# A change to a kernel

A Trainium2 kernel in Tile for eight cores. Each change is traced through the code before it is run; then its result is given, and at the end why.

## The inputs

From the reference program:

~~~python
kernel_name = 'mk_flamingo_gated_d1_seqx_r8_9386bf'
~~~

The reference program's inputs, by name, type and shape, before any split over the cores:

~~~text
x: bfloat16 [64, 64, 256]
ctx_1024: bfloat16 [64, 64, 128]
g_xattn: bfloat16 [1]
g_ffn: bfloat16 [1]
L0_xattn_Wq: bfloat16 [256, 256]
L0_xattn_bq: bfloat16 [256]
L0_xattn_Wk: bfloat16 [128, 256]
L0_xattn_bk: bfloat16 [256]
L0_xattn_Wv: bfloat16 [128, 256]
L0_xattn_bv: bfloat16 [256]
L0_xattn_Wkv_dca: bfloat16 [128, 512]
L0_xattn_bkv_dca: bfloat16 [512]
L0_xattn_qn_w: bfloat16 [16]
L0_xattn_qn_b: bfloat16 [16]
L0_xattn_kn_w: bfloat16 [16]
L0_xattn_kn_b: bfloat16 [16]
L0_xattn_kn_dca_w: bfloat16 [16]
L0_xattn_kn_dca_b: bfloat16 [16]
L0_xattn_Wo: bfloat16 [256, 256]
L0_xattn_bo: bfloat16 [256]
L0_ffn_gate_weight: bfloat16 [8, 256]
L0_ffn_w_gate: bfloat16 [8, 176, 256]
L0_ffn_w_up: bfloat16 [8, 176, 256]
L0_ffn_w_down: bfloat16 [8, 256, 176]
L0_ffn_sw_gate: bfloat16 [352, 256]
L0_ffn_sw_up: bfloat16 [352, 256]
L0_ffn_sw_down: bfloat16 [256, 352]
~~~

## The kernel

This version passes the check below. Lines that stand in the diff are not repeated here, as marked.

~~~python
import numpy as np
import ml_dtypes
from concourse import mybir
BF = mybir.dt.bfloat16
F32 = mybir.dt.float32
I32 = mybir.dt.int32
ACT = mybir.ActivationFunctionType
OP = mybir.AluOpType
AX = mybir.AxisListType
CORES = ("core_a", "core_b", "hbm")
WSZ = 880 + 512
def input_shard_spec():
    return {
        "x": (CORES, None, None),
        "ctx_1024": (CORES, None, None),
        "L0_ffn_w_gate": (CORES, None, None),
        "L0_ffn_w_up": (CORES, None, None),
        "L0_ffn_w_down": (CORES, None, None),
        "L0_ffn_sw_gate": (CORES, None),
        "L0_ffn_sw_up": (CORES, None),
        "L0_ffn_sw_down": (None, CORES),
    }
def _bf(a):
    return np.ascontiguousarray(a.astype(np.float32)).astype(ml_dtypes.bfloat16)
def _consts():
    ident = np.eye(128)
    j = np.arange(128) % 64
    ind = np.zeros((128, 128))
    ind[0] = j < 48
    ind[1] = j >= 48
    ones = np.zeros((128, 128))
    ones[0] = 1.0
    mask = np.stack([j < 48, j >= 48], 1).astype(np.float32)
    p = np.arange(128)
    tab = np.zeros((128, 10))
    tab[:, 0], tab[:, 1] = 1.0, 0.25
    for par in range(2):
        on = ((p // 16) % 2 == par).astype(np.float32)
        for i, sc in enumerate([4.0, 1.0, 4.0, 1.0]):
            tab[:, 2 + 4 * par + i] = sc * on
    pack = np.concatenate([ind, ones, mask, tab], 1)
    neg = np.zeros((2, 16, 2, 16, 2, 64))
    keys = np.arange(64)
    for ih in range(2):
        for jj in range(16):
            for w in range(2):
                neg[ih, jj, w, jj, ih, (keys >= 48) == (w == 1)] = -1.0
    return _bf(ident), _bf(pack), _bf(neg.reshape(64, 2048))
def kernel(tc, ins, outs):
    nc = tc.nc
    out = outs[0]
    x, ctx = ins["x"], ins["ctx_1024"]
    W = {k[3:]: v for k, v in ins.items() if k.startswith("L0_")}
    c_id, c_pk, c_ng = _consts()
    d_id = nc.inline_tensor(c_id, name="kident")
    d_pk = nc.inline_tensor(c_pk, name="kpack")
    d_ng = nc.inline_tensor(c_ng, name="kneg")
    cw_dram = nc.dram_tensor("cw_scratch", [2, 2048], BF)
    with (
        tc.sbuf_pool(name="wp", bufs=1) as wp,
        tc.sbuf_pool(name="ap", bufs=1) as ap,
        tc.sbuf_pool(name="sp", bufs=2) as sp,
        tc.psum_pool(name="pm", bufs=1) as pm,
    ):
        def a2():
            return pm.tile([128, 2, 512], F32, name="a2", tag="a2", bufs=3)
        def tpt():
            return pm.tile([128, 1024], BF, name="tp", tag="tp", bufs=1)
        def tpf():
            return pm.tile([128, 512], F32, name="tpf", tag="tp", bufs=1)
        def act_():
            return pm.tile([128, 1024], BF, name="ac", tag="ac", bufs=1)
        def acf():
            return pm.tile([128, 512], F32, name="acf", tag="ac", bufs=1)
        x_sb = ap.tile([128, 4, 256], BF, name="x_sb")
        xr = x[:, :, :].rearrange("(t b) s d -> (b s) t d", b=2)
        c_sb = ap.tile([128, 4, 128], BF, name="c_sb")
        identt = wp.tile([128, 128], BF, name="ident")
        ident = identt[:]
        wkv = wp.tile([128, 2, 512], BF, name="wkv")
# ... lines 81 to 86 stand in the diff
        nc.sync.dma_start(out=wkv[:, 0, 0:256], in_=W["xattn_Wk"][:, :])
        nc.scalar.dma_start(out=wkv[:, 1, :], in_=W["xattn_Wkv_dca"][:, :])
        nc.sync.dma_start(out=wkv[:, 0, 256:512], in_=W["xattn_Wv"][:, :])
# ... lines 90 to 95 stand in the diff
        nc.vector.memset(eps_hd[:], 16e-6)
        ball = wp.tile([128, 16, 3, 16], BF, name="ball")
        nc.vector.memset(ball[:], 0.0)
        bo = wp.tile([128, 256], BF, name="bo")
        nc.vector.memset(bo[:], 0.0)
        ctxm = ap.tile([128, 2, 8, 64], BF, name="ctxm")
        nc.vector.memset(ctxm[:], 0.0)
        nc.gpsimd.dma_start(out=ball[0:1, 0:8, 1:3, :], in_=W["xattn_bk"][:].rearrange("(o h t d) -> o h t d", o=1, h=8, t=2))
        nc.gpsimd.dma_start(out=ball[0:1, 8:16, 1:3, :], in_=W["xattn_bv"][:].rearrange("(o h t d) -> o h t d", o=1, h=8, t=2))
        bd = W["xattn_bkv_dca"][:].rearrange("(o t h d) -> o t h d", o=1, t=2, h=16)
        nc.gpsimd.dma_start(out=ball[1:2, :, 1, :], in_=bd[:, 0, :, :])
        nc.gpsimd.dma_start(out=ball[0:1, :, 0, :], in_=W["xattn_bq"][:].rearrange("(o h d) -> o h d", o=1, h=16))
        nc.gpsimd.dma_start(out=pk[:], in_=d_pk[:, :])
        nc.gpsimd.dma_start(out=ball[1:2, :, 2, :], in_=bd[:, 1, :, :])
        raw = wp.tile([128, 6], BF, name="raw")
# ... lines 111 to 118 stand in the diff
            nc.sync.dma_start(out=wn1[:, m, :], in_=W["ffn_" + a][0, 0:128, :])
            nc.sync.dma_start(out=wn2[0:48, m, :], in_=W["ffn_" + a][0, 128:176, :])
            nc.sync.dma_start(out=wn2[48:92, m, :], in_=W["ffn_" + b][:, :])
        wdn = wp.tile([128, 2, 220], BF, name="wdn")
        nc.sync.dma_start(out=wdn[:, :, 0:176], in_=W["ffn_w_down"][0, :, :].rearrange("(k p) f -> p k f", p=128))
        nc.sync.dma_start(out=wdn[:, :, 176:220], in_=W["ffn_sw_down"][:, :].rearrange("(k p) f -> p k f", p=128))
        gw = wp.tile([8, 256], BF, name="gw")
        nc.sync.dma_start(out=gw[:], in_=W["ffn_gate_weight"][:, :])
        wo = wp.tile([128, 2, 256], BF, name="wo")
        for c in range(2):
            nc.sync.dma_start(out=wo[64 * c:64 * c + 64, :, :], in_=W["xattn_Wo"][128 * c:128 * c + 128, :].rearrange("(k p) n -> p k n", p=64))
        negsel = wp.tile([64, 2048], BF, name="negsel")
        nc.gpsimd.dma_start(out=negsel[:], in_=d_ng[:, :])
        gb = wp.tile([128, 2], BF, name="gb")
        nc.gpsimd.dma_start(out=gb[:, 0:1], in_=ins["g_xattn"][:].partition_broadcast(128))
        nc.gpsimd.dma_start(out=gb[:, 1:2], in_=ins["g_ffn"][:].partition_broadcast(128))
        nc.gpsimd.dma_start(out=bo[0:1, :], in_=W["xattn_bo"][:].rearrange("(o n) -> o n", o=1))
        maxT = ap.tile([64, 4, 64], BF, name="maxT")
        vaug = ap.tile([128, 8, 8, 34], BF, name="vaug")
        mkf = wp.tile([128, 2], F32, name="mkf")
        nc.gpsimd.tensor_copy(out=mkf[:], in_=maskc)
        for i in range(2):
            nc.gpsimd.tensor_copy(
# ... lines 142 to 307 stand in the diff
                for bb in range(2):
                    for i in range(4):
                        b, ih, im = 2 * t + bb, i // 2, i % 2
                        nc.tensor.matmul(
# ... lines 312 to 323 stand in the diff
            for c in range(2):
                for bb in range(2):
                    for par in range(2):
                        for i in range(4):
                            b, ih, im = 2 * t + bb, i // 2, i % 2
                            nc.tensor.matmul(
# ... lines 330 to 350 stand in the diff
                c, im, par = hh // 4, (hh // 2) % 2, hh % 2
                for bb in range(2):
                    for ih in range(2):
                        nc.tensor.matmul(
                            s[64 * bb:64 * bb + 64, ih, hh * 34:hh * 34 + 34],
# ... lines 356 to 361 stand in the diff
            cn = sp.tile([128, 2, 2, 8, 16], BF, name="cn", tag="cn")
            for w in range(2):
                nc.vector.tensor_tensor(
                    out=cn[:, w, :, :, :], in0=v[:, :, :, 16 * w:16 * w + 16],
# ... lines 366 to 372 stand in the diff
                for w in range(2):
                    nc.tensor.matmul(s[:, k * 128:(k + 1) * 128], lhsT=cn[:, w, k, :, :].rearrange("p a b -> p (a b)"), rhs=ident, start=(w == 0), stop=(w == 1))
            nc.scalar.copy(out=ctxT[:, :, t * 128:(t + 1) * 128], in_=s[:, 0:256].rearrange("p (k n) -> p k n", k=2))
            nc.tensor.matmul(s[:, 256:512], lhsT=ones, rhs=bo[:], start=True, stop=False)
            for k in range(2):
                nc.tensor.matmul(s[:, 256:512], lhsT=ctxT[:, k, t * 128:(t + 1) * 128], rhs=wo[:, k, :], start=False, stop=(k == 1))
            nc.vector.scalar_tensor_tensor(out=x1[:, t, :], in0=s[:, 256:512], scalar=tg[:, 0:1], in1=x_sb[:, t, :], op0=OP.mult, op1=OP.add)
        x2T = ap.tile([128, 2, 512], BF, name="x2T")
        xlT = ap.tile([128, 2, 512], BF, name="xlT")
        cwb = ap.tile([128, 2, 8, 256], BF, name="cwb")
        def rsqrt_newton(r, v, eps):
            vh = sp.tile([128, 2], F32, name="vh", tag="vh")
            ve = sp.tile([128, 2], F32, name="ve", tag="ve")
            t = sp.tile([128, 2], F32, name="nt_", tag="nt_")
            nc.vector.tensor_scalar(out=ve[:], in0=v, scalar1=eps, scalar2=None, op0=OP.add)
            nc.vector.tensor_scalar(out=vh[:], in0=ve[:], scalar1=-0.5, scalar2=None, op0=OP.mult)
            nc.vector.tensor_scalar(out=r.bitcast(I32), in0=ve[:].bitcast(I32), scalar1=1, scalar2=None, op0=OP.arith_shift_right)
            nc.vector.tensor_scalar(out=r.bitcast(I32), in0=r.bitcast(I32), scalar1=-1, scalar2=0x5F3759DF, op0=OP.mult, op1=OP.add)
            for _ in range(3):
                nc.vector.tensor_tensor(out=t[:], in0=r, in1=r, op=OP.mult)
                nc.vector.tensor_tensor(out=t[:], in0=t[:], in1=vh[:], op=OP.mult)
# ... lines 394 to 400 stand in the diff
                last_exp.append(nc.scalar.activation(out=rs[:], in_=rs[:], func=ACT.Exp, scale=-0.5))
            else:
                rsqrt_newton(rs[:], mv[:, :, 1], 1e-5)
            ps, pl = tpt(), act_()
            for i in range(2):
                t = 2 * h + i
                xh = sp.tile([128, 256], BF, name="xh", tag="xh")
                nc.vector.tensor_scalar(out=xh[:], in0=x1[:, t, :], scalar1=mv[:, i, 0:1], scalar2=rs[:, i:i + 1], op0=OP.subtract, op1=OP.mult)
                for k in range(2):
                    nc.tensor.transpose(ps[:, k * 256 + i * 128:k * 256 + (i + 1) * 128], xh[:, k * 128:(k + 1) * 128], ident)
                xf = sp.tile([128, 256], F32, name="xf", tag="xf")
                nc.gpsimd.tensor_scalar(out=xf[:], in0=x1[:, t, :], scalar1=mv[:, i, 0:1], scalar2=rs[:, i:i + 1], op0=OP.subtract, op1=OP.mult)
                xl = sp.tile([128, 256], BF, name="xl", tag="xl")
                nc.gpsimd.tensor_tensor(out=xl[:], in0=xf[:], in1=xh[:], op=OP.subtract)
                for k in range(2):
                    nc.tensor.transpose(pl[:, k * 256 + i * 128:k * 256 + (i + 1) * 128], xl[:, k * 128:(k + 1) * 128], ident)
            nc.vector.tensor_copy(out=x2T[:, :, h * 256:(h + 1) * 256], in_=ps[:, 0:512].rearrange("p (k n) -> p k n", k=2))
            nc.scalar.copy(out=xlT[:, :, h * 256:(h + 1) * 256], in_=pl[:, 0:512].rearrange("p (k n) -> p k n", k=2))
        def route(h):
            lg = tpf()
            for i in range(2):
                t = 2 * h + i
                n = 0
                for src in (x2T, xlT):
                    for k in range(2):
                        nc.tensor.matmul(lg[:, i * 8:i * 8 + 8], lhsT=src[:, k, t * 128:(t + 1) * 128], rhs=gwT[:, k, :], start=(n == 0), stop=(n == 3))
                        n += 1
            lgv = lg[:, 0:16].rearrange("p (t e) -> p t e", e=8)
            sh = [128, 2, 8]
            m8 = sp.tile(sh, F32, name="m8", tag="m8")
            for i in range(2):
                nc.vector.max(out=m8[:, i, :], in_=lgv[:, i, :])
            ls = sp.tile(sh, F32, name="ls", tag="ls")
            nc.vector.tensor_tensor(out=ls[:], in0=lgv, in1=m8[:, :, 0:1].broadcast_to(sh), op=OP.subtract)
            mk = sp.tile(sh, F32, name="mk", tag="mk")
            nc.vector.tensor_tensor(out=mk[:], in0=lgv, in1=m8[:, :, 1:2].broadcast_to(sh), op=OP.is_ge)
            th = sp.tile(sh, F32, name="th", tag="th")
            nc.scalar.activation(out=th[:], in_=ls[:], func=ACT.Tanh, scale=0.5)
            den = sp.tile(sh, F32, name="den", tag="den")
            nc.vector.tensor_scalar(out=den[:], in0=th[:], scalar1=-1.0, scalar2=1.0, op0=OP.mult, op1=OP.add)
            nc.vector.reciprocal(out=den[:], in_=den[:])
            ee = sp.tile(sh, F32, name="ee", tag="ee")
            nc.vector.scalar_tensor_tensor(out=ee[:], in0=th[:], scalar=1.0, in1=den[:], op0=OP.add, op1=OP.mult)
            zz = sp.tile([128, 2], F32, name="zz", tag="zz")
            nc.vector.tensor_reduce(out=zz[:], in_=ee[:], axis=AX.X, op=OP.add)
            em = sp.tile(sh, F32, name="em", tag="em")
            nc.vector.tensor_tensor(out=em[:], in0=ee[:], in1=mk[:], op=OP.mult)
            z2 = sp.tile([128, 2], F32, name="z2", tag="z2")
            nc.vector.tensor_reduce(out=z2[:], in_=em[:], axis=AX.X, op=OP.add)
            nc.vector.scalar_tensor_tensor(out=z2[:], in0=zz[:], scalar=1e-20, in1=z2[:], op0=OP.mult, op1=OP.add)
            nc.vector.reciprocal(out=z2[:], in_=z2[:])
            cw = sp.tile(sh, BF, name="cw", tag="cw")
            nc.vector.tensor_tensor(out=cw[:], in0=em[:], in1=z2[:].unsqueeze(2).broadcast_to(sh), op=OP.mult)
            cwp = tpt()
            for i in range(2):
                nc.tensor.transpose(cwp[0:8, i * 128:(i + 1) * 128], cw[:, i, :], ident)
            cwT = sp.tile([8, 256], BF, name="cwT", tag="cwT")
# ... lines 458 to 471 stand in the diff
        route(0)
        ln2(1)
        route(1)
        hT = ap.tile([128, 2, 8, 2, 256], BF, name="hT")
        accs = []
        def gate_up(h, n, ps):
            e0, second = 2 * (n // 2), n % 2
            f, off = (92, 128) if second else (128, 0)
            for m in range(2):
                for j in range(2):
                    for k in range(2):
                        o = (2 * m + k) * 220 + off
                        nc.tensor.matmul(ps[0:f, m, j * 256:(j + 1) * 256], lhsT=every_w[:, e0 + j, o:o + f], rhs=x2T[:, k, h * 256:(h + 1) * 256], start=(k == 0), stop=(k == 1))
            sg = sp.tile([128, 512], BF, name="sg", tag="sg")
            nc.scalar.activation(out=sg[0:f, :], in_=ps[0:f, 0, :], func=ACT.Silu)
            nc.vector.tensor_tensor(out=hT[0:f, h, n, :, :].rearrange("p j n -> p (j n)"), in0=sg[0:f, :], in1=ps[0:f, 1, :], op=OP.mult)
        def down(h, n):
            e0, second = 2 * (n // 2), n % 2
            f, r, off = (92, 48, 1136) if second else (128, 128, 880)
            nc.vector.tensor_tensor(out=hT[0:r, h, n, :, :], in0=hT[0:r, h, n, :, :], in1=cwb[0:r, h, e0:e0 + 2, :], op=OP.mult)
            for j in range(2):
                for i in range(2):
                    nc.tensor.matmul(
                        accs[h][:, i * 256:(i + 1) * 256], lhsT=hT[0:f, h, n, j, i * 128:(i + 1) * 128],
                        rhs=every_w[0:f, e0 + j, off:off + 256], start=(n == 0 and j == 0 and i == 0),
                        stop=(n == 7 and j == 1 and i == 1), skip_group_check=True,
                    )
        mine = ap.tile([128, 4, 256], BF, name="mine")
        every = [ap.tile([128, 8, 512], BF, name=f"every{h}") for h in range(2)]
        ov = out[:, :, :].rearrange("b s d -> (b s) d").rearrange("(r h i p) d -> h p r i d", p=128, i=2, h=2)
        seq = [(h, n) for h in range(2) for n in range(8)]
        plan = {4: 1, 5: 1, 6: 1, 7: 1, 8: 2, 9: 2, 10: 2, 11: 1, 12: 1, 13: 1, 14: 1, 15: 2}
        done = 0
        with tc.collective(replica_groups=[list(range(8))], shared_outs=[e[:] for e in every], sems=2) as cc:
            recvs = cc.sems
            def finish(h):
                for i in range(2):
                    t = 2 * h + i
                    nc.vector.scalar_tensor_tensor(out=mine[:, t, :], in0=accs[h][:, i * 256:(i + 1) * 256], scalar=tg[:, 1:2], in1=x1[:, t, :], op0=OP.mult, op1=OP.add)
                cc.remote_dma_broadcast_einops(every[h][:], mine[:, 2 * h:2 * h + 2, :].rearrange("p t n -> p (t n)"), remote_sem=recvs[h], repeat="R p f -> S p R f")
                cc.wait_inc(recvs[h], 16, acquire=[every[h][:]])
                for i in range(2):
                    (nc.sync if i else nc.scalar).dma_start(out=ov[h][:, :, i, :], in_=every[h][:, :, i * 256:(i + 1) * 256])
            for s, (h, n) in enumerate(seq):
                gate_up(h, n, a2())
                for _ in range(plan.get(s, 0)):
                    dh, dn = seq[done]
                    if dn == 0:
                        accs.append(acf() if dh == 0 else tpf())
                    down(dh, dn)
                    done += 1
                    if dn == 7:
                        finish(dh)
            assert done == 15 or done == 16, done
            while done < 16:
                down(*seq[done])
                done += 1
                if done == 16:
                    finish(1)
~~~

## The check

Each version is built for the chip and then run in the instruction-level simulator with its race detector on. The run must end, and the outputs must be finite and agree with the reference within bounds. A version can fail by a data race, a semaphore race, a deadlock, NaN or inf, wrong values, a read of memory that it has not written, or a refusal by the build. The simulator fills memory that was never written with NaN and refuses most reads of bytes that still belong to an earlier tile. Tile gives a tile its slot at its first write; tiles of one tag take their slots in the order in which the code first writes them, while other ready work may be reordered; a deadlock over slots is found when the kernel is built.

## Change 1, to the kernel above

~~~diff
--- before.py
+++ after.py
@@ -81,6 +81,8 @@
         wq = wp.tile([128, 2, 256], BF, name="wq")
         pk = wp.tile([128, 268], BF, name="pk")
         ind, ones, maskc = pk[:, 0:128], pk[:, 128:256], pk[:, 256:258]
+        loads = tc.manual_schedule(engines={mybir.EngineType.Pool, mybir.EngineType.SP})
+        loads.__enter__()
         nc.sync.dma_start(out=x_sb[:, 0:2, :], in_=xr[:, 0:2, :])
         nc.scalar.dma_start(out=c_sb[:], in_=ctx[:, :, :].rearrange("(t b) s d -> (b s) t d", b=2))
         nc.gpsimd.dma_start(out=identt[:], in_=d_id[:, :])
@@ -90,6 +92,8 @@
         nc.scalar.dma_start(out=wq[:], in_=W["xattn_Wq"][:, :].rearrange("(k p) n -> p k n", p=128))
         nc.scalar.preload_act_table_set("natural_log_exp_and_others")
         nc.sync.dma_start(out=x_sb[:, 2:4, :], in_=xr[:, 2:4, :])
+        warm = wp.tile([128, 512], BF, name="warm")
+        nc.vector.memset(warm[:], 0.0)
         eps_ln = wp.tile([128, 1], F32, name="eps_ln")
         nc.vector.memset(eps_ln[:], 1e-5)
         eps_hd = wp.tile([128, 1], F32, name="eps_hd")
@@ -111,8 +115,6 @@
         for i, n in enumerate(["qn_w", "qn_b", "kn_w", "kn_b", "kn_dca_w", "kn_dca_b"]):
             (nc.sync if i < 3 else nc.gpsimd).dma_start(out=raw[:, i:i + 1], in_=W["xattn_" + n][:].partition_broadcast(8))
         lnc = wp.tile([128, 10], F32, name="lnc")
-        nc.vector.tensor_tensor(out=lnc[:, 0:6], in0=raw[:], in1=pk[:, 258:264], op=OP.mult)
-        nc.vector.tensor_tensor(out=lnc[:, 6:10], in0=raw[:, 2:6], in1=pk[:, 264:268], op=OP.mult)
         wn1 = wp.tile([128, 2, 256], BF, name="wn1")
         wn2 = wp.tile([92, 2, 256], BF, name="wn2")
         for m, (a, b) in enumerate([("w_gate", "sw_gate"), ("w_up", "sw_up")]):
@@ -142,166 +144,181 @@
                 out=vaug[:, :, :, 32 + i].rearrange("p b h -> p (b h)").unsqueeze(2),
                 in_=maskc[:, i:i + 1].unsqueeze(1).broadcast_to([128, 64, 1]),
             )
+        loads.__exit__(None, None, None)
+        xnT = ap.tile([128, 2, 512], BF, name="xnT")
+        kblk = ap.tile([128, 2, 2, 4, 2, 64], BF, name="kblk")
+        qT = ap.tile([128, 2, 512], BF, name="qT")
+        wkc = wp.tile([128, 2, 256], BF, name="wkc")
+        wqc = wp.tile([128, 2, 256], BF, name="wqc")
+        bcs = wp.tile([128, 16, 2], F32, name="bcs")
+        bc = wp.tile([128, 16, 2, 16], BF, name="bc")
+        tg = wp.tile([128, 2], F32, name="tg")
+        mine_w = ap.tile([128, WSZ], BF, name="mine_w")
+        every_w = ap.tile([128, 8, WSZ], BF, name="every_w")
+        gwT = wp.tile([128, 2, 8], BF, name="gwT")
+        hs = {}
         def center(dst, src, n):
-            s = sp.tile([128, 32], F32, name="cs", tag="cs")
-            nc.vector.tensor_reduce(out=s[:, 0:n], in_=src, axis=AX.X, op=OP.add)
+            c = sp.tile([128, 32], F32, name="cs", tag="cs")
+            nc.vector.tensor_reduce(out=c[:, 0:n], in_=src, axis=AX.X, op=OP.add)
             nc.vector.scalar_tensor_tensor(
-                out=dst, in0=s[:, 0:n].unsqueeze(2).broadcast_to([128, n, 16]), scalar=-1.0 / 16,
+                out=dst, in0=c[:, 0:n].unsqueeze(2).broadcast_to([128, n, 16]), scalar=-1.0 / 16,
                 in1=src, op0=OP.mult, op1=OP.add,
             )
-        def ln_stats(src, h, mv):
-            for i in range(2):
-                st = sp.tile([128, 6], F32, name="st", tag="st")
-                nc.vector.bn_stats(out=st[:], in_=src[:, 2 * h + i, :])
-                nc.vector.bn_aggr(out=mv[:, i, :], in_=st[:])
-        xnT = ap.tile([128, 2, 512], BF, name="xnT")
-        def ln1(h):
+        def ln_stats1(src, t, mv):
+            st = sp.tile([128, 6], F32, name="st", tag="st")
+            nc.vector.bn_stats(out=st[:], in_=src[:, t, :])
+            nc.vector.bn_aggr(out=mv[:, t % 2, :], in_=st[:])
+        def warm_up():
+            w = pm.tile([128, 2, 512], F32, name="wps", tag="a2", bufs=3)
+            for i in range(8):
+                nc.tensor.matmul(w[:, 0, :], lhsT=warm[:, 0:128], rhs=warm[:], start=True, stop=True)
+            hs["slotA"] = w
+        def xs(h):
             mv = sp.tile([128, 2, 2], F32, name="mv", tag="mv")
-            ln_stats(x_sb, h, mv)
+            for i in range(2):
+                ln_stats1(x_sb, 2 * h + i, mv)
+            hs["mv", h] = mv
+        def xr(h):
             rs = sp.tile([128, 2], F32, name="rs", tag="rs")
-            nc.scalar.activation(out=rs[:], in_=mv[:, :, 1], func=ACT.Ln, bias=eps_ln[:])
+            nc.scalar.activation(out=rs[:], in_=hs["mv", h][:, :, 1], func=ACT.Ln, bias=eps_ln[:])
             nc.scalar.activation(out=rs[:], in_=rs[:], func=ACT.Exp, scale=-0.5)
-            ps = act_()
-            for i in range(2):
-                xn = sp.tile([128, 256], BF, name="xn", tag="xn")
-                nc.vector.tensor_scalar(out=xn[:], in0=x_sb[:, 2 * h + i, :], scalar1=mv[:, i, 0:1], scalar2=rs[:, i:i + 1], op0=OP.subtract, op1=OP.mult)
+            hs["rs", h] = rs
+        def xn(h):
+            mv, rs = hs["mv", h], hs["rs", h]
+            hs["xnp", h] = ps = act_()
+            for i in range(2):
+                t = sp.tile([128, 256], BF, name="xn", tag="xn")
+                (nc.gpsimd if h else nc.vector).tensor_scalar(out=t[:], in0=x_sb[:, 2 * h + i, :], scalar1=mv[:, i, 0:1], scalar2=rs[:, i:i + 1], op0=OP.subtract, op1=OP.mult)
                 for k in range(2):
-                    nc.tensor.transpose(ps[:, k * 256 + i * 128:k * 256 + (i + 1) * 128], xn[:, k * 128:(k + 1) * 128], ident)
-            nc.scalar.copy(out=xnT[:, :, h * 256:(h + 1) * 256], in_=ps[:, 0:512].rearrange("p (k n) -> p k n", k=2))
-        warm = wp.tile([128, 512], BF, name="warm")
-        nc.vector.memset(warm[:], 0.0)
-        wps = a2()
-        for i in range(9):
-            nc.tensor.matmul(wps[:, 0, :], lhsT=warm[:, 0:128], rhs=warm[:], start=True, stop=True)
-        ln1(0)
-        cps = tpt()
-        for t in range(4):
-            nc.tensor.transpose(cps[:, t * 128:(t + 1) * 128], c_sb[:, t, :], ident)
-        cv = cps[:, 0:512].rearrange("p (b s) -> p b s", s=64)
-        nc.scalar.copy(out=ctxm[:, 0, :, 0:48], in_=cv[:, :, 0:48])
-        nc.scalar.copy(out=ctxm[:, 1, :, 48:64], in_=cv[:, :, 48:64])
-        wkc = wp.tile([128, 2, 256], BF, name="wkc")
-        center(wkc[:, 0, :].rearrange("p (h d) -> p h d", d=16), wkv[:, 0, :].rearrange("p (h t d) -> p h t d", t=2, d=16)[:, :, 0, :], 16)
-        center(wkc[:, 1, :].rearrange("p (h d) -> p h d", d=16), wkv[:, 1, 0:256].rearrange("p (h d) -> p h d", d=16), 16)
-        bcs = wp.tile([128, 16, 2], F32, name="bcs")
-        bc = wp.tile([128, 16, 2, 16], BF, name="bc")
-        nc.vector.tensor_reduce(out=bcs[:], in_=ball[:, :, 0:2, :], axis=AX.X, op=OP.add)
-        nc.vector.scalar_tensor_tensor(
-            out=bc[:].rearrange("p h t d -> p (h t) d"), in0=bcs[:].rearrange("p h t -> p (h t)").unsqueeze(2).broadcast_to([128, 32, 16]),
-            scalar=-1.0 / 16, in1=ball[:, :, 0:2, :], op0=OP.mult, op1=OP.add,
-        )
-        wqc = wp.tile([128, 2, 256], BF, name="wqc")
-        center(wqc[:].rearrange("p k (h d) -> p (k h) d", d=16), wq[:].rearrange("p k (h d) -> p (k h) d", d=16), 32)
-        def head_norm(ps, tag):
-            sq = sp.tile([128, 512], BF, name="sq", tag="sq")
-            nc.scalar.activation(out=sq[:], in_=ps, func=ACT.Square)
-            ss = sp.tile([128, 32], F32, name="ss", tag="ss")
-            nc.vector.tensor_reduce(out=ss[:], in_=sq[:].rearrange("p (h d) -> p h d", d=16), axis=AX.X, op=OP.add)
-            rr = sp.tile([128, 32], F32, name="rr", tag="rr")
-            nc.scalar.activation(out=rr[:], in_=ss[:], func=ACT.Ln, bias=eps_hd[:])
-            nc.scalar.activation(out=rr[:], in_=rr[:], func=ACT.Exp, scale=-0.5)
-            nt = sp.tile([128, 512], BF, name="nt", tag=tag)
-            nc.vector.tensor_tensor(
-                out=nt[:].rearrange("p (h d) -> p h d", d=16), in0=ps.rearrange("p (h d) -> p h d", d=16),
-                in1=rr[:].unsqueeze(2).broadcast_to([128, 32, 16]), op=OP.mult,
+                    nc.tensor.transpose(ps[:, k * 256 + i * 128:k * 256 + (i + 1) * 128], t[:, k * 128:(k + 1) * 128], ident)
+        def xe(h):
+            nc.scalar.copy(out=xnT[:, :, h * 256:(h + 1) * 256], in_=hs["xnp", h][:, 0:512].rearrange("p (k n) -> p k n", k=2))
+        def ct():
+            hs["cps"] = cps = tpt()
+            for t in range(4):
+                nc.tensor.transpose(cps[:, t * 128:(t + 1) * 128], c_sb[:, t, :], ident)
+        def ce():
+            cv = hs["cps"][:, 0:512].rearrange("p (b s) -> p b s", s=64)
+            nc.scalar.copy(out=ctxm[:, 0, :, 0:48], in_=cv[:, :, 0:48])
+            nc.scalar.copy(out=ctxm[:, 1, :, 48:64], in_=cv[:, :, 48:64])
+        def ck():
+            center(wkc[:, 0, :].rearrange("p (h d) -> p h d", d=16), wkv[:, 0, :].rearrange("p (h t d) -> p h t d", t=2, d=16)[:, :, 0, :], 16)
+            center(wkc[:, 1, :].rearrange("p (h d) -> p h d", d=16), wkv[:, 1, 0:256].rearrange("p (h d) -> p h d", d=16), 16)
+        def cq():
+            center(wqc[:].rearrange("p k (h d) -> p (k h) d", d=16), wq[:].rearrange("p k (h d) -> p (k h) d", d=16), 32)
+        def cb(j):
+            nc.vector.tensor_reduce(out=bcs[:, :, j], in_=ball[:, :, j, :], axis=AX.X, op=OP.add)
+            nc.vector.scalar_tensor_tensor(
+                out=bc[:, :, j, :], in0=bcs[:, :, j:j + 1].broadcast_to([128, 16, 16]),
+                scalar=-1.0 / 16, in1=ball[:, :, j, :], op0=OP.mult, op1=OP.add,
             )
-            return nt
-        kblk = ap.tile([128, 2, 2, 4, 2, 64], BF, name="kblk")
-        qT = ap.tile([128, 2, 512], BF, name="qT")
-        def k_part(h, ps, tp):
+        def lnc_cols():
+            nc.vector.tensor_tensor(out=lnc[:, 0:6], in0=raw[:], in1=pk[:, 258:264], op=OP.mult)
+            nc.vector.tensor_tensor(out=lnc[:, 6:10], in0=raw[:, 2:6], in1=pk[:, 264:268], op=OP.mult)
+        def kp(h):
+            ps = hs["k", h] = hs["slotA"][:, 0, :] if h == 0 else tpf()[:]
             for i in range(2):
                 o = ps[:, i * 256:(i + 1) * 256]
                 b0 = 4 * h + 2 * i
                 for w in range(2):
                     nc.tensor.matmul(o, lhsT=ctxm[:, w, b0:b0 + 2, :].rearrange("p b s -> p (b s)"), rhs=wkc[:, w, :], start=(w == 0), stop=False)
                 nc.tensor.matmul(o, lhsT=ind, rhs=bc[:, :, 1, :], start=False, stop=True)
-            nt = head_norm(ps, "ntk")
-            for i in range(2):
-                for c in range(2):
-                    nc.tensor.transpose(tp[:, c * 256 + i * 128:c * 256 + (i + 1) * 128], nt[:, i * 256 + c * 128:i * 256 + (c + 1) * 128], ident)
-            v = tp[:, 0:512].rearrange("p (c b s) -> p (c b) s", c=2, b=4)
-            for par in range(2):
-                o = kblk[:, h, :, :, par, :].rearrange("p c b s -> p (c b) s")
-                for w, (s0, s1) in enumerate([(0, 48), (48, 64)]):
-                    j = 2 + 4 * par + 2 * w
-                    if par:
-                        nc.scalar.activation(out=o[:, :, s0:s1], in_=v[:, :, s0:s1], func=ACT.Identity, scale=lnc[:, j:j + 1], bias=lnc[:, j + 1:j + 2])
-                    else:
-                        nc.vector.tensor_scalar(out=o[:, :, s0:s1], in0=v[:, :, s0:s1], scalar1=lnc[:, j:j + 1], scalar2=lnc[:, j + 1:j + 2], op0=OP.mult, op1=OP.add)
-        def q_part(h, ps, tp):
+        def qp(h):
+            ps = hs["q", h] = hs["slotA"][:, 1, :] if h == 0 else acf()[:]
             for i in range(2):
                 t = 2 * h + i
                 o = ps[:, i * 256:(i + 1) * 256]
                 for k in range(2):
                     nc.tensor.matmul(o, lhsT=xnT[:, k, t * 128:(t + 1) * 128], rhs=wqc[:, k, :], start=(k == 0), stop=False)
                 nc.tensor.matmul(o, lhsT=ones, rhs=bc[:, :, 0, :], start=False, stop=True)
-            nt = head_norm(ps, "ntq")
+        def sq(w, h):
+            hs["sq", w, h] = t = sp.tile([128, 512], BF, name="sq", tag="sq" + w)
+            nc.scalar.activation(out=t[:], in_=hs[w, h], func=ACT.Square)
+        def red(w, h):
+            hs["ss", w, h] = t = sp.tile([128, 32], F32, name="ss", tag="ss" + w)
+            nc.vector.tensor_reduce(out=t[:], in_=hs["sq", w, h][:].rearrange("p (h d) -> p h d", d=16), axis=AX.X, op=OP.add)
+        def rt(w, h):
+            hs["rr", w, h] = t = sp.tile([128, 32], F32, name="rr", tag="rr" + w)
+            nc.scalar.activation(out=t[:], in_=hs["ss", w, h][:], func=ACT.Ln, bias=eps_hd[:])
+            nc.scalar.activation(out=t[:], in_=t[:], func=ACT.Exp, scale=-0.5)
+        def mu(w, h):
+            hs["nt", w, h] = t = sp.tile([128, 512], BF, name="nt", tag="nt" + w)
+            nc.vector.tensor_tensor(
+                out=t[:].rearrange("p (h d) -> p h d", d=16), in0=hs[w, h].rearrange("p (h d) -> p h d", d=16),
+                in1=hs["rr", w, h][:].unsqueeze(2).broadcast_to([128, 32, 16]), op=OP.mult,
+            )
+        def tr(w, h):
+            hs["T", w, h] = tp = tpt() if w == "k" else act_()
+            nt = hs["nt", w, h]
             for i in range(2):
                 for c in range(2):
                     nc.tensor.transpose(tp[:, c * 256 + i * 128:c * 256 + (i + 1) * 128], nt[:, i * 256 + c * 128:i * 256 + (c + 1) * 128], ident)
+        def ke(h):
+            v = hs["T", "k", h][:, 0:512].rearrange("p (c b s) -> p (c b) s", c=2, b=4)
+            for par in range(2):
+                o = kblk[:, h, :, :, par, :].rearrange("p c b s -> p (c b) s")
+                for w, (s0, s1) in enumerate([(0, 48), (48, 64)]):
+                    j = 2 + 4 * par + 2 * w
+                    if par or h:
+                        nc.scalar.activation(out=o[:, :, s0:s1], in_=v[:, :, s0:s1], func=ACT.Identity, scale=lnc[:, j:j + 1], bias=lnc[:, j + 1:j + 2])
+                    else:
+                        nc.vector.tensor_scalar(out=o[:, :, s0:s1], in0=v[:, :, s0:s1], scalar1=lnc[:, j:j + 1], scalar2=lnc[:, j + 1:j + 2], op0=OP.mult, op1=OP.add)
+        def qe(h):
             nc.scalar.activation(
-                out=qT[:, :, h * 256:(h + 1) * 256], in_=tp[:, 0:512].rearrange("p (c n) -> p c n", c=2),
+                out=qT[:, :, h * 256:(h + 1) * 256], in_=hs["T", "q", h][:, 0:512].rearrange("p (c n) -> p c n", c=2),
                 func=ACT.Identity, scale=lnc[:, 0:1], bias=lnc[:, 1:2],
             )
-        def v_part(g, ps):
+        def vp(g):
+            hs["v", g] = ps = acf()
             for bl in range(4):
                 b = 4 * g + bl
-                for par in range(2):
-                    o = ps[64 * par:64 * par + 64, bl * 128:(bl + 1) * 128]
-                    vm = wkv[:, 0, :].rearrange("p (c r m t d) -> p c r m t d", c=2, r=2, t=2, d=16)[:, :, par, :, 1, :]
-                    vd = wkv[:, 1, 256:512].rearrange("p (c r m) -> p c r m", c=2, r=2)[:, :, par, :]
-                    vbi = ball[:].rearrange("p (c r m) t d -> p c r m t d", c=2, r=2)[:, :, par, :, 2, :]
+                for ih in range(2):
+                    o = ps[64 * ih:64 * ih + 64, bl * 128:(bl + 1) * 128]
+                    vm = wkv[:, 0, :].rearrange("p (c r m t d) -> p c r m t d", c=2, r=2, t=2, d=16)[:, :, ih, :, 1, :]
+                    vd = wkv[:, 1, 256:512].rearrange("p (c r m) -> p c r m", c=2, r=2)[:, :, ih, :]
+                    vbi = ball[:].rearrange("p (c r m) t d -> p c r m t d", c=2, r=2)[:, :, ih, :, 2, :]
                     nc.tensor.matmul(o, lhsT=ctxm[:, 0, b, :], rhs=vm, start=True, stop=False)
                     nc.tensor.matmul(o, lhsT=ctxm[:, 1, b, :], rhs=vd, start=False, stop=False)
                     nc.tensor.matmul(o, lhsT=ind[:, 0:64], rhs=vbi, start=False, stop=True)
+        def ve(g):
             for w in range(2):
                 nc.scalar.activation(
                     out=vaug[:, 4 * g:4 * g + 4, :, 16 * w:16 * w + 16].rearrange("p b h d -> p (b h) d"),
-                    in_=ps.rearrange("p (h d) -> p h d", d=16), func=ACT.Copy, scale=mkf[:, w:w + 1],
+                    in_=hs["v", g][:].rearrange("p (h d) -> p h d", d=16), func=ACT.Copy, scale=mkf[:, w:w + 1],
                 )
-        fa = a2()
-        k_part(0, fa[:, 0, :], tpt())
-        q_part(0, fa[:, 1, :], act_())
-        sa = a2()
-        v_part(0, sa[:, 0, :])
-        v_part(1, sa[:, 1, :])
-        ln1(1)
-        sb = a2()
-        k_part(1, sb[:, 0, :], tpt())
-        q_part(1, sb[:, 1, :], act_())
-        mine_w = ap.tile([128, WSZ], BF, name="mine_w")
-        every_w = ap.tile([128, 8, WSZ], BF, name="every_w")
-        tp = tpt()
-        for m in range(2):
+        def wt():
+            nc.gpsimd.memset(mine_w[64:128, 1136:1392], 0.0)
+            tp = act_()
+            for m in range(2):
+                for k in range(2):
+                    o = (2 * m + k) * 220
+                    nc.tensor.transpose(tp[:, o:o + 128], wn1[:, m, k * 128:(k + 1) * 128], ident)
+                    nc.tensor.transpose(tp[:, o + 128:o + 220], wn2[:, m, k * 128:(k + 1) * 128], ident[0:92, 0:92])
+            nc.scalar.copy(out=mine_w[:, 0:880], in_=tp[:, 0:880])
+            tp = tpt()
             for k in range(2):
-                o = (2 * m + k) * 220
-                nc.tensor.transpose(tp[:, o:o + 128], wn1[:, m, k * 128:(k + 1) * 128], ident)
-                nc.tensor.transpose(tp[:, o + 128:o + 220], wn2[:, m, k * 128:(k + 1) * 128], ident[0:92, 0:92])
-        nc.scalar.copy(out=mine_w[:, 0:880], in_=tp[:, 0:880])
-        tp = act_()
-        for k in range(2):
-            nc.tensor.transpose(tp[:, k * 128:(k + 1) * 128], wdn[:, k, 0:128], ident)
-            nc.tensor.transpose(tp[0:92, 256 + k * 128:256 + (k + 1) * 128], wdn[:, k, 128:220], ident)
-        for k in range(2):
-            nc.tensor.transpose(tp[:, 512 + k * 8:512 + k * 8 + 8], gw[:, k * 128:(k + 1) * 128], ident[0:8, 0:8])
-        nc.vector.memset(mine_w[64:128, 1136:1392], 0.0)
-        nc.vector.tensor_copy(out=mine_w[:, 880:1136], in_=tp[:, 0:256])
-        nc.vector.tensor_copy(out=mine_w[0:92, 1136:1392], in_=tp[0:92, 256:512])
-        gwT = wp.tile([128, 2, 8], BF, name="gwT")
-        nc.vector.tensor_copy(out=gwT[:], in_=tp[:, 512:528].rearrange("p (k e) -> p k e", k=2))
-        with tc.collective(replica_groups=[list(range(8))], shared_outs=[every_w[:]], sems=1) as cc:
-            (recv,) = cc.sems
-            cc.remote_dma_broadcast_einops(every_w[:], mine_w[:], remote_sem=recv, repeat="R p f -> S p R f")
-            cc.wait_inc(recv, 16, acquire=[every_w[:]])
-        tg = wp.tile([128, 2], F32, name="tg")
-        nc.scalar.activation(out=tg[:], in_=gb[:], func=ACT.Exp, scale=2.0)
-        nc.vector.tensor_scalar(out=tg[:], in0=tg[:], scalar1=1.0, scalar2=None, op0=OP.add)
-        nc.vector.reciprocal(out=tg[:], in_=tg[:])
-        nc.vector.tensor_scalar(out=tg[:], in0=tg[:], scalar1=-2.0, scalar2=1.0, op0=OP.mult, op1=OP.add)
+                nc.tensor.transpose(tp[:, k * 128:(k + 1) * 128], wdn[:, k, 0:128], ident)
+                nc.tensor.transpose(tp[0:92, 256 + k * 128:256 + (k + 1) * 128], wdn[:, k, 128:220], ident)
+            for k in range(2):
+                nc.tensor.transpose(tp[:, 512 + k * 8:512 + k * 8 + 8], gw[:, k * 128:(k + 1) * 128], ident[0:8, 0:8])
+            nc.scalar.copy(out=mine_w[:, 880:1136], in_=tp[:, 0:256])
+            nc.scalar.copy(out=mine_w[0:92, 1136:1392], in_=tp[0:92, 256:512])
+            nc.scalar.copy(out=gwT[:], in_=tp[:, 512:528].rearrange("p (k e) -> p k e", k=2))
+            with tc.collective(replica_groups=[list(range(8))], shared_outs=[every_w[:]], sems=1) as cc:
+                (recv,) = cc.sems
+                cc.remote_dma_broadcast_einops(every_w[:], mine_w[:], remote_sem=recv, repeat="R p f -> S p R f")
+                cc.wait_inc(recv, 16, acquire=[every_w[:]])
+        def tgu():
+            nc.scalar.activation(out=tg[:], in_=gb[:], func=ACT.Exp, scale=2.0)
+            nc.vector.tensor_scalar(out=tg[:], in0=tg[:], scalar1=1.0, scalar2=None, op0=OP.add)
+            nc.vector.reciprocal(out=tg[:], in_=tg[:])
+            nc.vector.tensor_scalar(out=tg[:], in0=tg[:], scalar1=-2.0, scalar2=1.0, op0=OP.mult, op1=OP.add)
         ctxT = ap.tile([128, 2, 512], BF, name="ctxT")
         last_exp = []
         x1 = ap.tile([128, 4, 256], F32, name="x1")
-        def scores(t, st):
+        sts = [dict() for _ in range(4)]
+        def S(t):
+            st = sts[t]
             h = t // 2
             s = a2()
             for c in range(2):
@@ -312,12 +329,17 @@
                             s[64 * ih:64 * ih + 64, im, c * 256 + bb * 128:c * 256 + bb * 128 + 128], lhsT=qT[32 * i:32 * i + 32, c, b * 64:(b + 1) * 64],
                             rhs=kblk[32 * i:32 * i + 32, h, c, b % 4, :, :].rearrange("p i s -> p (i s)"), start=True, stop=True,
                         )
+            st["s"] = st["sn"] = s
+        def M(t):
+            st = sts[t]
+            s = st["s"]
             mx = sp.tile([128, 16, 2], BF, name="mx", tag="mx")
             s3 = s[:].rearrange("p c (h s) -> p (c h) s", s=64)
             nc.vector.tensor_reduce(out=mx[:, :, 0], in_=s3[:, :, 0:48], axis=AX.X, op=OP.max)
             nc.vector.tensor_reduce(out=mx[:, :, 1], in_=s3[:, :, 48:64], axis=AX.X, op=OP.max)
             st["mx"] = mx
-        def probs(t, st):
+        def P(t):
+            st = sts[t]
             h = t // 2
             s = a2()
             sv = s[:].rearrange("p m (c r b q) -> p m c r b q", c=2, r=2, b=2)
@@ -330,21 +352,31 @@
                                 sv[64 * ih:64 * ih + 64, im, c, par, bb, :], lhsT=kblk[32 * i:32 * i + 32, h, c, b % 4, par, :],
                                 rhs=qT[32 * i:32 * i + 32, c, b * 64:(b + 1) * 64], start=(c + bb + par == 0), stop=False, skip_group_check=True,
                             )
-            tp = tpt()
+            st["sT"] = s
+        def MT(t):
+            st = sts[t]
+            tp = st["sn"][0:32, 0, 0:64].bitcast(BF)
             nc.tensor.transpose(tp[0:32, 0:128], st["mx"][:].rearrange("p h w -> p (h w)"), ident)
             for ih in range(2):
                 nc.vector.tensor_copy(out=maxT[32 * ih:32 * ih + 32, t, :], in_=tp[0:32, 64 * ih:64 * ih + 64])
+            s = st["sT"]
+            sv = s[:].rearrange("p m (c r b q) -> p m c r b q", c=2, r=2, b=2)
             for j in range(16):
                 im, c, bb, par = j // 8, (j // 4) % 2, (j // 2) % 2, j % 2
                 nc.tensor.matmul(
                     sv[:, im, c, par, bb, :], lhsT=negsel[:, j * 128:(j + 1) * 128],
                     rhs=maxT[:, t, :], start=False, stop=(j % 8 == 7), skip_group_check=True,
                 )
+            st["sT"] = s
+        def E(t):
+            st = sts[t]
+            s = st["sT"]
             pT = sp.tile([128, 2, 2, 2, 2, 64], BF, name="pT", tag="pT")
             for m in range(2):
                 last_exp.append(nc.scalar.activation(out=pT[:, m, :, :, :, :].rearrange("p c r b q -> p (c r b q)"), in_=s[:, m, :], func=ACT.Exp))
             st["p"] = pT
-        def pv(t, st):
+        def V(t):
+            st = sts[t]
             pT = st["p"]
             s = a2()
             for hh in range(8):
@@ -356,6 +388,10 @@
                             lhsT=pT[64 * ih:64 * ih + 64, im, c, par, bb, :],
                             rhs=vaug[64 * ih:64 * ih + 64, 2 * t + bb, hh, :], start=True, stop=True,
                         )
+            st["v"] = s
+        def N(t):
+            st = sts[t]
+            s = st["v"]
             v = s[:, :, 0:272].rearrange("p r (h n) -> p r h n", n=34)
             rc = sp.tile([128, 2, 8, 2], F32, name="rc", tag="rc")
             nc.vector.reciprocal(out=rc[:], in_=v[:, :, :, 32:34])
@@ -366,7 +402,8 @@
                     in1=rc[:, :, :, w:w + 1].broadcast_to([128, 2, 8, 16]), op=OP.mult,
                 )
             st["cn"] = cn
-        def oproj(t, st):
+        def O(t):
+            st = sts[t]
             cn = st["cn"]
             s = acf()
             for k in range(2):
@@ -394,7 +431,8 @@
                 nc.vector.scalar_tensor_tensor(out=r, in0=t[:], scalar=1.5, in1=r, op0=OP.add, op1=OP.mult)
         def ln2(h):
             mv = sp.tile([128, 2, 2], F32, name="mv2", tag="mv2")
-            ln_stats(x1, h, mv)
+            for i in range(2):
+                ln_stats1(x1, 2 * h + i, mv)
             rs = sp.tile([128, 2], F32, name="rs2", tag="rs2")
             if h == 0:
                 nc.scalar.activation(out=rs[:], in_=mv[:, :, 1], func=ACT.Ln, bias=eps_ln[:])
@@ -458,14 +496,15 @@
             nc.vector.tensor_copy(out=cwT[:], in_=cwp[0:8, 0:256])
             nc.sync.dma_start(out=cw_dram[h, :].rearrange("(e n) -> e n", e=8), in_=cwT[:])
             nc.sync.dma_start(out=cwb[:, h, :, :].rearrange("p e n -> p (e n)"), in_=cw_dram[h, :].partition_broadcast(128))
-        sts = [dict() for _ in range(4)]
-        S, P, V, O = scores, probs, pv, oproj
-        order = [(S, 0), (S, 1), (P, 0), (S, 2), (P, 1), (V, 0), (S, 3), (V, 1), (O, 0), (P, 2), (O, 1), (P, 3), (ln2, 0), (V, 2), (V, 3), (O, 2), (O, 3)]
-        for fn, t in order:
-            if fn is ln2:
-                ln2(t)
-            else:
-                fn(t, sts[t])
+        with tc.manual_schedule(engines={mybir.EngineType.PE, mybir.EngineType.Activation, mybir.EngineType.DVE}):
+            warm_up()
+            xs(0); xr(0); ct(); xn(0); ce(); ck(); xe(0); cb(1); kp(0); cq(); cb(0); sq("k", 0); qp(0)
+            red("k", 0); sq("q", 0); lnc_cols(); rt("k", 0); red("q", 0); mu("k", 0); rt("q", 0); tr("k", 0); ke(0)
+            mu("q", 0); tr("q", 0); xs(1); qe(0)
+            S(0); xr(1); S(1); kp(1); M(0); sq("k", 1); xn(1); P(0); xe(1); qp(1); red("k", 1); MT(0); sq("q", 1); rt("k", 1); M(1)
+            E(0); mu("k", 1); tr("k", 1); P(1); MT(1); red("q", 1); ke(1); rt("q", 1); E(1); vp(0); mu("q", 1); ve(0); tr("q", 1); V(0); qe(1)
+            N(0); S(2); tgu(); V(1); vp(1); N(1); ve(1); S(3); O(0); M(2); P(2); O(1); wt(); MT(2); M(3); E(2)
+            P(3); MT(3); E(3); ln2(0); V(2); N(2); V(3); N(3); O(2); O(3)
         pre = nc.scalar.preload_act_table_set("silu_and_others")
         for e in last_exp:
             tc.add_manual_dep(pre.ins, e.ins.name, mybir.DependencyInfo(mybir.DependencyClass.NoSync, mybir.DependencyReason.DATA), reason="table")
~~~

### Trace

1. The hunks in order.
- Loads: `tc.manual_schedule` over Pool and SP is entered by hand. `warm` is allocated and zeroed earlier.
- `lnc` products leave the load section and become `lnc_cols()`.
- The load schedule is exited. `ln1`, `head_norm`, `k_part`, `q_part` and `v_part` become small functions sharing `hs`. PSUM tags `a2`, `tp` and `ac` are reused in another order. SBUF tags split into `sqk/sqq`, `ssk/ssq`, `rrk/rrq`. The second half's normalised x moves to GpSimd, and the weight broadcast moves into `wt()`.
- `scores/probs/pv/oproj` split into `S, M, P, MT, E, V, N, O`. The max transpose goes into the score tile instead of a `tp` tile.
- `ln2` calls `ln_stats1` twice.
- The order list becomes straight calls under `manual_schedule` of PE, Activation and DVE.

2. Names. `xr` is first the rearranged input, then `def xr(h)`. Both loads through it, `in_=xr[:, 0:2, :]` and `in_=xr[:, 2:4, :]`, run before the `def`. Inside `def sq` and `def xn` the tile is bound to `t`, so no function overwrites itself. The local `ve` in `rsqrt_newton` hides only the outer function. `hs[w, h]` with w "k" or "q" finds the APs stored by `kp` and `qp`; `("sq", w, h)` is a different key. Closed.

3. Load section. Can fixed Pool and SP order form a cycle? Pool DMAs into `ball` and `bo` wait for DVE memsets, and those wait on no Pool work. The Pool copies into `mkf` and `vaug` read `maskc`, whose DMA `nc.gpsimd.dma_start(out=pk[:], ...)` precedes them and waits for none of them. SP issues loads only, in the printed lines. Lines 90 to 95 are partly seen in the diff. No cycle appears.

4. Producer before consumer, first pass. `xs(0)` gives `mv`, `xr(0)` gives `rs`, `xn(0)` gives the transposes, `xe(0)` fills `xnT[:, :, 0:256]`. `ce` and `ck` precede `kp(0)`, as does `cb(1)`, which writes `bc[:, :, 1, :]`. `cq`, `cb(0)` and `xe(0)` precede `qp(0)`. `lnc_cols()` precedes `ke(0)` and `qe(0)`. `S(0)` reads `qT` and `kblk` of half 0 after both. In `cb`, `bcs[:, :, j:j + 1]` broadcast to [128,16,16] matches `ball[:, :, j, :]`.

5. Second half. `S(2)` reads half 1: `ke(1)` and `qe(1)` are before it. `V(0)` and `V(1)` read `vaug` batches 0 to 3, from `ve(0)`; `V(2)` and `V(3)` read 4 to 7, from `ve(1)`, which precedes `S(3)`. `tgu()` precedes `O(0)`, the first reader of `tg`. `ln2(0)` reads `x1` blocks 0 and 1, written by `O(0)` and `O(1)`. All first reads follow writes.

6. Tag `a2`, three slots. `w` takes A and lives until `mu("q",0)`; `S(0)` takes B, `S(1)` takes C. Both score tiles now live until their `MT`, because of `tp = st["sn"][0:32, 0, 0:64].bitcast(BF)`. Does `P(0)`, before `MT(0)`, find a slot? A is released by `mu("q",0)`, which is earlier on DVE and depends on nothing later. `P(1)` comes after `MT(0)` and `E(0)`, so B and A are available. `V(0)` comes after `MT(1)`. `S(2)` and `V(1)` use slots freed by `E(1)` and `N(0)`. At `P(2)`, `S(2)` and `S(3)` hold two; the third was freed by `N(1)`. At `P(3)` only `S(3)` remains after `MT(2)` and `E(2)`. `V(2)` and `V(3)` follow `E(3)`. No slot cycle.

7. Tag `tp`, one slot: `ct` until `ce`, `tr("k",0)` until `ke(0)`, `kp(1)` until `mu("k",1)`, `tr("k",1)` until `ke(1)`, then `wt`'s second tile, then `ln2`'s `ps`. Each last reader is written before the next first writer.

8. Tag `ac`, one slot: `xn(0)`/`xe(0)`, `tr("q",0)`/`qe(0)`, `xn(1)`/`xe(1)`, then `qp(1)`, read last by `mu("q",1)`. The code says `vp(0); mu("q",1); ve(0)`, so `vp(0)` is first written in code before the old tile's last read. Is this a deadlock? PE stops at `vp(0)` until DVE does `mu("q",1)`. That needs `rt("q",1)` on ACT, behind `ke(1)`, whose PE transposes precede `vp(0)`. On DVE it stands behind `MT(1)` copies and `red("q",1)`, whose PE producers also precede `vp(0)`. `E(1)` comes after `rt("q",1)` on ACT. Nothing that `mu("q",1)` needs lies after `vp(0)` on PE, so the wait ends. This relies on the order being fixed per engine, as the `engines=` argument indicates, and on the release covering all accessors. Afterwards `tr("q",1)` waits for `ve(0)`, `vp(1)` for `qe(1)`, `O(0)` for `ve(1)`; all come earlier.

9. SBUF rotating tags with two buffers. `mx`: `M(2)` needs `MT(0)`, `M(3)` needs `MT(1)`; both earlier. `pT`: `E(2)` needs `V(0)`, `E(3)` needs `V(1)`. `cn`: `N(2)` needs `O(0)`, `N(3)` needs `O(1)`. `xn`: the GpSimd tiles need the transposes of `xn(0)`. Closed. The split tags add under 3 KiB.

10. The bitcast transpose. 64 fp32 columns become 128 bf16 columns, 256 bytes per partition, in bank 0 of the score tile. `mx` is [128, 32] bf16, so the result [32, 128] fits and the dtype matches. The Trainium skill's PSUM page says a 2-byte transpose fills aligned words in pairs; unit step, even count and column 0 satisfy that. It also clears the bank's bits: does that break an open accumulation? The open group of `P(t)` is in another `a2` tile, hence other banks. The scores in the overwritten columns were consumed by `M(t)`; the transpose needs `mx`, so it follows those reads.

11. Split accumulation. `P(t)` leaves groups open, and `MT(t)` adds `negsel` with `start=False`. Between `P(0)` and `MT(0)` come `qp(1)` in `ac` and ACT work. No `start=True` hits that tile's two banks before `MT`'s eight matmuls per bank, so the sums survive.

12. `slotA`. Warm-up matmuls write bank 0, then `kp(0)` starts afresh there; `qp(0)` uses bank 1. Within a bank the second 256-column group starts after the first has finished, and finished data is not cleared by `start`. Readers `sq` and `mu` follow both.

13. Engine legality. `xn(1)` on GpSimd uses `x_sb`, `mv`, `rs` and an SBUF output, so no PSUM. `nc.gpsimd.memset(mine_w[64:128, ...])` is SBUF and precedes the ACT copy over partitions 0 to 91, an overlap that is tracked; partitions 92 to 127 stay zero. The ACT copies out of PSUM in `wt` write SBUF.

14. Collective in `wt()`. The send reads `mine_w` after all its writers in code, with its own semaphore. Which engine carries the wait is not printed. Its prerequisites are earlier in each core's order, and all eight cores run the same order, so no cross-core cycle is seen.

15. Tables. `pre` still depends on every `last_exp`. The other Exp and Ln of the manual block, including `tgu()`, are ahead of `E(3)` in fixed ACT order.

16. No fault was met. The riskiest access is `vp(0)` claiming the single `ac` slot before `mu("q",1)`; it closes because that DVE instruction depends only on PE work issued before `vp(0)`. The next is the bitcast transpose into the score tile, closed by its dependence on `mx`. The forecast is a pass, with residual doubt over the builder's handling of manual order.

Verdict before the run: it passes the check (chance of passing: 77 in 100).

### Result

The version passed the check.

## Why change 1 passed

A near version deadlocked:

~~~text
concourse.bass_interp.DeadlockException: Deadlock detected!
Tile tp_395 (needed by I-396, InstMatmult from kernel.py::356) is waiting for a slot of tag 'tp' (without tag= or offset=, a tile's tag is its name) of pool 'pm' (bufs=1); all of that tag's slots are held by tpf_331.
If the tiles on a line above must be live at the same time, raise bufs= for their tag or give some of them another tag.
Core 0, ins I-397, InstTensorCopy from kernel.py::358 deadlocked waiting for instruction I-396, InstMatmult from kernel.py::356 to complete in instruction I-397
[cut]
~~~

From that version to this one (the hunks that bear on the fault; 4 others are left out):

~~~diff
--- before.py
+++ after.py
@@ -327,5 +330,5 @@
                             rhs=kblk[32 * i:32 * i + 32, h, c, b % 4, :, :].rearrange("p i s -> p (i s)"), start=True, stop=True,
                         )
-            st["s"] = s
+            st["s"] = st["sn"] = s
         def M(t):
             st = sts[t]
@@ -353,5 +356,5 @@
         def MT(t):
             st = sts[t]
-            tp = tpt()
+            tp = st["sn"][0:32, 0, 0:64].bitcast(BF)
             nc.tensor.transpose(tp[0:32, 0:128], st["mx"][:].rearrange("p h w -> p (h w)"), ident)
             for ih in range(2):
~~~

The easiest place to break is the single `tp` slot around `MT(0)`. `kp(1)` takes it with `tpf()[:]`, and its last reader is `mu("k", 1)`. The fixed order runs `red("k", 1); MT(0); ...; mu("k", 1)`, so `MT(0)`'s DVE copies into `maxT` stand ahead of that reader.

The version holds because `MT` takes no new tile: `tp = st["sn"][0:32, 0, 0:64].bitcast(BF)` writes into the score tile that `S` stored. Its old scores were read by `M(t)`, and the transpose reads `st["mx"]`, which `M(t)` makes.

The near version had `tp = tpt()` there. Its message says that `tp_395`, needed by I-396, waits while `tpf_331` holds the slot, and that I-397, an `InstTensorCopy`, waits for I-396. By the hunk's old line numbers, line 356 is the max transpose (I-396) and line 358 the copy into `maxT` (I-397). `tpf_331` is `kp(1)`'s tile: counting one number per tile and per instruction in the printed order from 331 gives exactly 395 for the tile of `MT(0)`. On DVE `mu("k", 1)` sits behind I-397, so the slot is never released. The rule comes from the code and message: with `bufs=1` and a fixed engine order, a tile's last reader may not stand, on its in-order engine, behind work that depends on the next tile. In the kernel before the change, `probs` also called `tpt()`, but every `k_part` had been written in full before it, its k tile was an `a2` half, and no `manual_schedule` fixed the order.

On a chip. No chip run of this version is shown, and a pass in the simulator leaves that open.

The trace in hindsight. The forecast was right. Step 7 decides it: its list of `tp` holders rightly has no `MT` tile; step 10 closes the reuse that replaces it.

Step 15 is false in "The other Exp and Ln of the manual block, including `tgu()`, are ahead of `E(3)`": `ln2(0)` comes after `E(3)`. Its Exp is covered by `last_exp.append`, and its Ln precedes that Exp.

Step 6 guesses slot identity at `S(2)` and `V(1)`; `E(0)`, `MT(1)` and `E(1)` already vacate all three slots before `V(0)`.

Step 3 is false in "Lines 90 to 95 are partly seen in the diff": all six stand in the second hunk. They hold nothing that changes its conclusion.

The result settles the doubt about fixed order and `vp(0)` for the simulator. Step 14's open question has an answer: `wait_inc` here itself executes nothing and holds no engine; later accesses of `every_w` wait.

To carry over. When a change fixes the engine order, check for each one-slot PSUM tag that the old tile's last reader does not stand, on its in-order engine, behind an instruction that depends on the next tile of that tag.
